# A change to a kernel

A Trainium2 kernel in Tile for eight cores. Each change is traced through the code before it is run; then its result is given, and at the end why.

## The inputs

From the reference program:

~~~python
kernel_name = 'mk_prb_d1_jaxref_r4_f7141c'
~~~

The reference program's inputs, by name, type and shape, before any split over the cores:

~~~text
L0_attn_input_tensor: bfloat16 [8, 512, 256]
L0_attn_ln_gamma: bfloat16 [256]
L0_attn_ln_beta: bfloat16 [256]
L0_attn_W_in: bfloat16 [256, 1160]
L0_attn_b_in: bfloat16 [1160]
L0_attn_A_log: bfloat16 [8]
L0_attn_D_skip: bfloat16 [8]
L0_attn_dt_bias: bfloat16 [8]
L0_attn_W_out: bfloat16 [512, 256]
L0_attn_b_out: bfloat16 [256]
L0_ffn_Wq: bfloat16 [256, 256]
L0_ffn_bq: bfloat16 [256]
L0_ffn_Wk: bfloat16 [256, 256]
L0_ffn_bk: bfloat16 [256]
L0_ffn_Wv: bfloat16 [256, 256]
L0_ffn_bv: bfloat16 [256]
L0_ffn_Wo: bfloat16 [256, 256]
L0_ffn_bo: bfloat16 [256]
L0_ffn_router_w: bfloat16 [256, 1]
L0_ffn_router_b: bfloat16 [1]
L0_ffn_W1: bfloat16 [4, 256, 1024]
L0_ffn_b1: bfloat16 [4, 1024]
L0_ffn_W2: bfloat16 [4, 1024, 256]
L0_ffn_b2: bfloat16 [4, 256]
L0_ffn_ln1_g: bfloat16 [256]
L0_ffn_ln1_b: bfloat16 [256]
L0_ffn_ln2_g: bfloat16 [256]
L0_ffn_ln2_b: bfloat16 [256]
~~~

## The kernel

This version passes the check below.

~~~python
from concourse import bass, mybir
from concourse.bass import MemoryType
BF = mybir.dt.bfloat16
F32 = mybir.dt.float32
F16 = mybir.dt.float16
I32 = mybir.dt.int32
ACT = mybir.ActivationFunctionType
OP = mybir.AluOpType
AX = mybir.AxisListType
EPS = 1e-5
def input_shard_spec():
    return {"L0_attn_input_tensor": (("core_a", "core_b", "hbm"), None, None)}
def bc(ap, dim, n):
    s = list(ap.shape)
    return ap.unsqueeze(dim).broadcast_to(s[:dim] + [n] + s[dim:])
def kernel(tc, ins, outs):
    nc = tc.nc
    V, S, T, G = nc.vector, nc.scalar, nc.tensor, nc.gpsimd
    A = {k[8:]: v for k, v in ins.items() if k.startswith("L0_attn_")}
    F = {k[7:]: v for k, v in ins.items() if k.startswith("L0_ffn_")}
    x_in = A["input_tensor"]
    import contextlib
    es = contextlib.ExitStack()
    with es:
        cst = es.enter_context(tc.tile_pool(name="cst", bufs=1))
        es_a = contextlib.ExitStack()
        pha = es_a.enter_context(tc.tile_pool(name="pha", bufs=1))
        wk = es_a.enter_context(tc.tile_pool(name="wk", bufs=2))
        def ct(shape, dt, name):
            return cst.tile(shape, dt, name=name, tag=name)
        def at(shape, dt, name):
            return pha.tile(shape, dt, name=name, tag=name)
        x_sb = ct([128, 4, 256], BF, "x_sb")
        for tb in range(4):
            nc.sync.dma_start(out=x_sb[:, tb, :], in_=x_in[0, tb * 128:(tb + 1) * 128, :])
        def load_w(name, src, eng, kd, n):
            t = (at if name in ("win", "wq", "wkk", "wv", "wout") else ct)([128, kd, n], BF, name)
            eng.dma_start(out=t[:], in_=src.rearrange("(k p) n -> p k n", p=128))
            return t
        wq = load_w("wq", F["Wq"][:, :], nc.scalar, 2, 256)
        wkk = load_w("wkk", F["Wk"][:, :], nc.scalar, 2, 256)
        vr = ct([64, 128], BF, "vr")
        def row(r, src, n):
            nc.gpsimd.dma_start(out=vr[r:r + n, :], in_=src.rearrange("(r c) -> r c", c=128))
        row(0, A["ln_gamma"][:], 2)
        row(2, A["ln_beta"][:], 2)
        row(4, A["b_in"][1024:1152], 1)
        nc.gpsimd.dma_start(out=vr[5:6, 0:64], in_=A["b_in"][1088:1152].unsqueeze(0))
        nc.gpsimd.dma_start(out=vr[5:6, 64:128], in_=A["b_in"][1024:1088].unsqueeze(0))
        row(6, F["bq"][:], 2)
        row(8, F["bk"][:], 2)
        nc.gpsimd.dma_start(out=vr[10:42, :], in_=F["b1"].rearrange("e (r c) -> (e r) c", c=128))
        def bcast(name, src, n):
            t = ct([128, n], BF, name)
            nc.sync.dma_start(out=t[:], in_=bc(src, 0, 128))
            return t
        win = load_w("win", A["W_in"][:, :], nc.sync, 2, 1160)
        wv = load_w("wv", F["Wv"][:, :], nc.scalar, 2, 256)
        bin_b = bcast("bin_b", A["b_in"][:], 1160)
        dtb_b = bcast("dtb_b", A["dt_bias"][:], 8)
        alog_b = bcast("alog_b", A["A_log"][:], 8)
        dsk_b = bcast("dsk_b", A["D_skip"][:], 8)
        bv_b = bcast("bv_b", F["bv"][:], 256)
        wo = load_w("wo", F["Wo"][:, :], nc.sync, 2, 256)
        wout = load_w("wout", A["W_out"][:, :], nc.sync, 4, 256)
        bo_b = bcast("bo_b", F["bo"][:], 256)
        bout_b = bcast("bout_b", A["b_out"][:], 256)
        g1_b = bcast("g1_b", F["ln1_g"][:], 256)
        b1l_b = bcast("b1l_b", F["ln1_b"][:], 256)
        g2_b = bcast("g2_b", F["ln2_g"][:], 256)
        b2l_b = bcast("b2l_b", F["ln2_b"][:], 256)
        rw_b = bcast("rw_b", F["router_w"].rearrange("a b -> (a b)"), 256)
        rb_b = bcast("rb_b", F["router_b"][:], 1)
        b2_b = bcast("b2_b", F["b2"].rearrange("e n -> (e n)"), 1024)
        w1 = ct([128, 4, 2, 1024], BF, "w1")
        w2 = ct([128, 4, 8, 256], BF, "w2")
        for e in range(4):
            nc.sync.dma_start(out=w1[:, e], in_=F["W1"][e].rearrange("(k p) n -> p k n", p=128))
            nc.sync.dma_start(out=w2[:, e], in_=F["W2"][e].rearrange("(k p) n -> p k n", p=128))
        one_bf = ct([128, 128], BF, "one_bf")
        V.memset(one_bf[:], 1.0)
        one_h = ct([128, 128], F16, "one_h")
        V.memset(one_h[:], 1.0)
        ident = ct([128, 128], BF, "ident")
        G.affine_select(out=ident[:], in_=one_bf[:], pattern=[[-1, 128]], compare_op=OP.is_equal, fill=0.0, base=0, channel_multiplier=1)
        tri_bf = ct([128, 128], BF, "tri_bf")
        G.affine_select(out=tri_bf[:], in_=one_bf[:], pattern=[[1, 128]], compare_op=OP.is_ge, fill=0.0, base=0, channel_multiplier=-1)
        tri_h = ct([128, 128], F16, "tri_h")
        G.affine_select(out=tri_h[:], in_=one_h[:], pattern=[[1, 128]], compare_op=OP.is_ge, fill=0.0, base=0, channel_multiplier=-1)
        u_h = ct([128, 128], F16, "u_h")
        G.affine_select(out=u_h[:], in_=one_h[:], pattern=[[-1, 128]], compare_op=OP.is_gt, fill=0.0, base=0, channel_multiplier=1)
        hm = ct([128, 8], F32, "hm")
        V.memset(hm[:], 1.0)
        G.affine_select(out=hm[:], in_=hm[:], pattern=[[-16, 8]], compare_op=OP.is_ge, fill=0.0, base=0, channel_multiplier=1)
        G.affine_select(out=hm[:], in_=hm[:], pattern=[[16, 8]], compare_op=OP.is_ge, fill=0.0, base=15, channel_multiplier=-1)
        nhalf = ct([128, 8], F32, "nhalf")
        V.memset(nhalf[:], -0.5)
        def ln_stats(src, name, n):
            st = ct([128, n, 6], F32, name + "st")
            mv = ct([128, n, 2], F32, name + "mv")
            for i in range(n):
                V.bn_stats(out=st[:, i, :], in_=src(i))
            for i in range(n):
                V.bn_aggr(out=mv[:, i, :], in_=st[:, i, :])
            return mv
        psA = es_a.enter_context(tc.tile_pool(name="psA", bufs=2, space=MemoryType.PSUM))
        psS = es_a.enter_context(tc.tile_pool(name="psS", bufs=2, space=MemoryType.PSUM))
        psO = es_a.enter_context(tc.tile_pool(name="psO", bufs=2, space=MemoryType.PSUM))
        def pA(dt=F32, n=512):
            return psA.tile([128, n], dt, name="pA", tag="pA")
        mv = ln_stats(lambda i: x_sb[:, i, :], "x", 4)
        rs = ct([128, 8], F32, "rs")
        ve = ct([128, 8], F32, "ve")
        V.tensor_scalar(out=ve[:, 0:4], in0=mv[:, :, 1], scalar1=EPS, scalar2=None, op0=OP.add)
        V.scalar_tensor_tensor(out=ve[:, 4:8], in0=ve[:, 0:4], scalar=EPS, in1=mv[:, :, 1], op0=OP.mult, op1=OP.add)
        G.tensor_tensor(out=rs[:], in0=ve[:], in1=nhalf[:], op=OP.pow)
        xn = ct([128, 4, 256], F32, "xn")
        xnb = at([128, 4, 256], BF, "xnb")
        nmb = at([128, 4, 256], BF, "nmb")
        for i in range(4):
            V.tensor_scalar(out=xnb[:, i, :], in0=x_sb[:, i, :], scalar1=mv[:, i, 0:1], scalar2=rs[:, i:i + 1], op0=OP.subtract, op1=OP.mult)
        for i in range(4):
            V.tensor_scalar(out=nmb[:, i, :], in0=x_sb[:, i, :], scalar1=mv[:, i, 0:1], scalar2=rs[:, 4 + i:5 + i], op0=OP.subtract, op1=OP.mult)
        for i in range(4):
            G.tensor_scalar(out=xn[:, i, :], in0=x_sb[:, i, :], scalar1=mv[:, i, 0:1], scalar2=rs[:, i:i + 1], op0=OP.subtract, op1=OP.mult)
        vc = ct([128, 64], F32, "vc")
        pt = pA(BF, 1024)
        T.transpose(pt[:, 0:42], vr[0:42, :], ident[0:42, 0:42])
        V.tensor_copy(out=vc[:, 0:42], in_=pt[:, 0:42])
        xT = at([128, 2, 512], BF, "xT")
        uT = at([128, 2, 512], BF, "uT")
        for kd in range(2):
            pt = pA(BF, 1024)
            for tb in range(4):
                T.transpose(pt[:, tb * 128:(tb + 1) * 128], xnb[:, tb, kd * 128:(kd + 1) * 128], ident[:])
            S.copy(out=xT[:, kd, :], in_=pt[:, 0:512])
        qT = at([128, 2, 512], BF, "qT")
        kT = at([128, 2, 512], BF, "kT")
        kz = [at([128, 512], BF, "kz%d" % h) for h in range(16)]
        vaug = at([128, 4, 16, 17], BF, "vaug")
        G.memset(vaug[:], 1.0)
        def proj_fm(dst, w, col, m):
            p = pA()
            for kd in range(2):
                T.matmul(p[:], lhsT=w[:, kd, m * 128:(m + 1) * 128], rhs=xT[:, kd, :], start=(kd == 0), stop=(kd == 1))
            return p
        for m in range(2):
            p = proj_fm(qT, wq, 6, m)
            V.tensor_scalar(out=qT[:, m, :], in0=p[:], scalar1=vc[:, 6 + m:7 + m], scalar2=0.25, op0=OP.add, op1=OP.mult)
            p = proj_fm(kT, wkk, 8, m)
            V.tensor_scalar(out=kT[:, m, :], in0=p[:], scalar1=vc[:, 8 + m:9 + m], scalar2=None, op0=OP.add)
            for h in range(m * 8, m * 8 + 8):
                V.tensor_scalar(out=kz[h][:], in0=kT[:, m, :], scalar1=hm[:, h % 8:h % 8 + 1], scalar2=None, op0=OP.mult)
        for kb in range(4):
            p = pA()
            for kd in range(2):
                T.matmul(p[:, 0:256], lhsT=xT[:, kd, kb * 128:(kb + 1) * 128], rhs=wv[:, kd, :], start=(kd == 0), stop=(kd == 1))
            V.tensor_tensor(out=vaug[:, kb, :, 0:16], in0=p[:, 0:256].rearrange("p (h d) -> p h d", d=16), in1=bv_b[:].rearrange("p (h d) -> p h d", d=16), op=OP.add)
        attn = ct([128, 4, 256], BF, "attn")
        o_sb = ct([128, 4, 16], F32, "o_rz")
        ptp = es_a.enter_context(tc.tile_pool(name="ptp", bufs=4))
        for half in range(2):
            o = [psO.tile([128, 16, 17], F32, name="o", tag="o") for _ in range(2)]
            for h in range(16):
                sc = psS.tile([128, 4, 256], F32, name="sc", tag="sc")
                for kb in range(4):
                    T.matmul(sc[:, kb, :], lhsT=kz[h][:, kb * 128:(kb + 1) * 128], rhs=qT[:, h // 8, half * 256:(half + 1) * 256], start=True, stop=True)
                pt = ptp.tile([128, 4, 256], BF, name="pt", tag="pt")
                S.activation(out=pt[:], in_=sc[:], func=ACT.Exp)
                for q in range(2):
                    for kb in range(4):
                        T.matmul(o[q][:, h, :], lhsT=pt[:, kb, q * 128:(q + 1) * 128], rhs=vaug[:, kb, h, :], start=(kb == 0), stop=(kb == 3))
            for q in range(2):
                qb = half * 2 + q
                V.reciprocal(out=o_sb[:, qb, :], in_=o[q][:, :, 16])
                V.tensor_tensor(out=attn[:, qb, :].rearrange("p (h d) -> p h d", d=16), in0=o[q][:, :, 0:16], in1=bc(o_sb[:, qb, :], 2, 16), op=OP.mult)
        for kd in range(2):
            pt = pA(BF, 1024)
            for tb in range(4):
                T.transpose(pt[:, tb * 128:(tb + 1) * 128], nmb[:, tb, kd * 128:(kd + 1) * 128], ident[:])
            V.tensor_scalar(out=uT[:, kd, :], in0=pt[:, 0:512], scalar1=vc[:, kd:kd + 1], scalar2=vc[:, 2 + kd:3 + kd], op0=OP.mult, op1=OP.add)
        wcb = at([128, 2, 128], BF, "wcb")
        G.tensor_copy(out=wcb[:, :, 0:64], in_=win[:, :, 1088:1152])
        G.tensor_copy(out=wcb[:, :, 64:128], in_=win[:, :, 1024:1088])
        btm = at([128, 4, 128], BF, "btm")
        G.memset(btm[:], 0.0)
        dtp = ct([128, 4, 8], F32, "dtp")
        dbias = ct([128, 8], F32, "dbias")
        V.tensor_tensor(out=dbias[:], in0=bin_b[:, 1152:1160], in1=dtb_b[:], op=OP.add)
        for tb in range(4):
            p = pA()
            for kd in range(2):
                T.matmul(p[:, 0:136], lhsT=uT[:, kd, tb * 128:(tb + 1) * 128], rhs=win[:, kd, 1024:1160], start=(kd == 0), stop=(kd == 1))
            V.tensor_tensor(out=dtp[:, tb, :], in0=p[:, 128:136], in1=dbias[:], op=OP.add)
            V.tensor_tensor(out=btm[:, tb, 0:64], in0=p[:, 0:64], in1=bin_b[:, 1024:1088], op=OP.add)
        dab = ct([128, 32], F32, "dab")
        dtv = ct([128, 4, 8], F32, "dtv")
        dtf = dtp[:].rearrange("p a b -> p (a b)")
        V.scalar_tensor_tensor(out=dab[:], in0=dtf, scalar=-1.0, in1=dtf, op0=OP.mult, op1=OP.min)
        S.activation(out=dab[:], in_=dab[:], func=ACT.Exp)
        S.activation(out=dab[:], in_=dab[:], func=ACT.Ln, bias=1.0)
        V.scalar_tensor_tensor(out=dtv[:].rearrange("p a b -> p (a b)"), in0=dtf, scalar=0.0, in1=dab[:], op0=OP.max, op1=OP.add)
        aneg = ct([128, 8], F32, "aneg")
        S.activation(out=aneg[:], in_=alog_b[:], func=ACT.Exp)
        dta = ct([128, 4, 8], F16, "dta")
        dtt = ct([128, 4, 8], F32, "dtt")
        V.tensor_tensor(out=dtt[:], in0=dtv[:], in1=bc(aneg[:], 1, 4), op=OP.mult)
        V.tensor_scalar(out=dta[:], in0=dtt[:], scalar1=-1.0, scalar2=-60000.0, op0=OP.mult, op1=OP.max)
        pd = pA()
        dflat = dta[:].rearrange("p a b -> p (a b)")
        T.matmul(pd[:, 0:32], lhsT=tri_h[:], rhs=dflat, start=True, stop=True)
        T.matmul(pd[:, 32:64], lhsT=u_h[:], rhs=dflat, start=True, stop=True)
        T.matmul(pd[:, 64:96], lhsT=one_h[:], rhs=dflat, start=True, stop=True)
        dec = ct([128, 3, 4, 8], F32, "dec")
        S.activation(out=dec[:].rearrange("p a b c -> p (a b c)"), in_=pd[:, 0:96], func=ACT.Exp)
        bT = at([128, 512], BF, "bT")
        cT = at([128, 512], BF, "cT")
        G.memset(bT[64:128, :], 0.0)
        p = pA()
        for kd in range(2):
            T.matmul(p[:], lhsT=win[:, kd, 1024:1152], rhs=uT[:, kd, :], start=(kd == 0), stop=(kd == 1))
        V.tensor_scalar(out=bT[0:64, :], in0=p[0:64, :], scalar1=vc[0:64, 4:5], scalar2=None, op0=OP.add)
        p = pA()
        for kd in range(2):
            T.matmul(p[:], lhsT=wcb[:, kd, :], rhs=uT[:, kd, :], start=(kd == 0), stop=(kd == 1))
        V.tensor_scalar(out=cT[:], in0=p[:], scalar1=vc[:, 5:6], scalar2=None, op0=OP.add)
        xs = at([128, 4, 512], BF, "xs")
        sz = at([128, 4, 512], BF, "sz")
        dtx = at([128, 4, 512], BF, "dtx")
        dtxe = at([128, 4, 512], BF, "dtxe")
        xd = at([128, 4, 512], BF, "xd")
        ded = ct([128, 4, 8], F32, "ded")
        V.tensor_tensor(out=ded[:], in0=dec[:, 1], in1=dtv[:], op=OP.mult)
        def hv(ap):
            return ap.rearrange("p (h d) -> p h d", d=64)
        for tb in range(4):
            p = pA()
            for kd in range(2):
                T.matmul(p[:], lhsT=uT[:, kd, tb * 128:(tb + 1) * 128], rhs=win[:, kd, 512:1024], start=(kd == 0), stop=(kd == 1))
            V.tensor_tensor(out=xs[:, tb, :], in0=p[:], in1=bin_b[:, 512:1024], op=OP.add)
            V.tensor_tensor(out=hv(dtx[:, tb, :]), in0=hv(xs[:, tb, :]), in1=bc(dtv[:, tb, :], 2, 64), op=OP.mult)
            G.tensor_tensor(out=hv(dtxe[:, tb, :]), in0=hv(xs[:, tb, :]), in1=bc(ded[:, tb, :], 2, 64), op=OP.mult)
            G.tensor_tensor(out=hv(xd[:, tb, :]), in0=hv(xs[:, tb, :]), in1=bc(dsk_b[:], 2, 64), op=OP.mult)
        for tb in range(4):
            p = pA()
            for kd in range(2):
                T.matmul(p[:], lhsT=uT[:, kd, tb * 128:(tb + 1) * 128], rhs=win[:, kd, 0:512], start=(kd == 0), stop=(kd == 1))
            zt = wk.tile([128, 512], BF, name="zt", tag="zt")
            th = wk.tile([128, 512], BF, name="th", tag="th")
            V.tensor_tensor(out=zt[:], in0=p[:], in1=bin_b[:, 0:512], op=OP.add)
            S.activation(out=th[:], in_=zt[:], func=ACT.Tanh, scale=0.5)
            V.scalar_tensor_tensor(out=sz[:, tb, :], in0=th[:], scalar=1.0, in1=zt[:], op0=OP.add, op1=OP.mult)
        yT = at([128, 4, 512], BF, "yT")
        st_bf = None
        st_f = None
        for c in range(4):
            cs = slice(c * 128, (c + 1) * 128)
            pg = pA()
            T.matmul(pg[:, 0:128], lhsT=bT[:, cs], rhs=cT[:, cs], start=True, stop=True)
            gm = wk.tile([128, 128], BF, name="gm", tag="gm")
            V.tensor_tensor(out=gm[:], in0=pg[:, 0:128], in1=tri_bf[:], op=OP.mult)
            dr = wk.tile([128, 8, 128], F16, name="dr", tag="dr")
            G.tensor_tensor(out=dr[:], in0=bc(tri_h[:], 1, 8), in1=bc(dta[:, c, :], 2, 128), op=OP.mult)
            L = wk.tile([128, 8, 128], BF, name="L", tag="L")
            for hh in range(2):
                pl = pA()
                T.matmul(pl[:], lhsT=u_h[:], rhs=dr[:, hh * 4:hh * 4 + 4, :].rearrange("p a b -> p (a b)"), start=True, stop=True)
                S.activation(out=L[:, hh * 4:hh * 4 + 4, :].rearrange("p a b -> p (a b)"), in_=pl[:], func=ACT.Exp)
            M = wk.tile([128, 8, 128], BF, name="M", tag="M")
            V.tensor_tensor(out=M[:], in0=L[:], in1=bc(gm[:], 1, 8), op=OP.mult)
            py = pA()
            for h in range(8):
                T.matmul(py[:, h * 64:(h + 1) * 64], lhsT=M[:, h, :], rhs=dtx[:, c, h * 64:(h + 1) * 64], start=True, stop=True)
            y = wk.tile([128, 512], BF, name="y", tag="y")
            V.tensor_tensor(out=y[:], in0=py[:], in1=xd[:, c, :], op=OP.add)
            if c > 0:
                pi = pA()
                T.matmul(pi[:], lhsT=cT[:, cs], rhs=st_bf[:], start=True, stop=True)
                yi = wk.tile([128, 512], BF, name="yi", tag="yi")
                V.tensor_tensor(out=hv(yi[:]), in0=hv(pi[:]), in1=bc(dec[:, 0, c, :], 2, 64), op=OP.mult)
                V.tensor_tensor(out=y[:], in0=y[:], in1=yi[:], op=OP.add)
            V.tensor_tensor(out=y[:], in0=y[:], in1=sz[:, c, :], op=OP.mult)
            pt = pA(BF, 1024)
            for j in range(4):
                T.transpose(pt[:, j * 128:(j + 1) * 128], y[:, j * 128:(j + 1) * 128], ident[:])
            V.tensor_scalar(out=yT[:, :, cs], in0=pt[:, 0:512].rearrange("p (j t) -> p j t", j=4), scalar1=0.5, scalar2=None, op0=OP.mult)
            if c < 3:
                ps = pA()
                T.matmul(ps[:], lhsT=btm[:, c, :], rhs=dtxe[:, c, :], start=True, stop=True)
                nf = wk.tile([128, 512], F32, name="st_f", tag="st_f")
                nb = wk.tile([128, 512], BF, name="st_bf", tag="st_bf")
                if st_f is None:
                    V.tensor_copy(out=nf[:], in_=ps[:])
                else:
                    tmp = wk.tile([128, 512], F32, name="sttmp", tag="sttmp")
                    G.tensor_tensor(out=hv(tmp[:]), in0=hv(st_f[:]), in1=bc(dec[:, 2, c, :], 2, 64), op=OP.mult)
                    V.tensor_tensor(out=nf[:], in0=tmp[:], in1=ps[:], op=OP.add)
                G.tensor_copy(out=nb[:], in_=nf[:])
                st_f, st_bf = nf, nb
        base = ct([128, 4, 256], F32, "base")
        xx = at([128, 4, 256], F32, "xx")
        G.tensor_tensor(out=xx[:], in0=x_sb[:], in1=xn[:], op=OP.add)
        G.tensor_tensor(out=xx[:], in0=xx[:], in1=bc(bout_b[:], 1, 4), op=OP.add)
        for tb in range(4):
            p = pA()
            for j in range(4):
                T.matmul(p[:, 0:256], lhsT=yT[:, j, tb * 128:(tb + 1) * 128], rhs=wout[:, j, :], start=(j == 0), stop=(j == 3))
            V.tensor_tensor(out=base[:, tb, :], in0=p[:, 0:256], in1=xx[:, tb, :], op=OP.add)
        es_a.close()
        phb = es.enter_context(tc.tile_pool(name="phb", bufs=1))
        def bt(shape, dt, name):
            return phb.tile(shape, dt, name=name, tag=name)
        psB = es.enter_context(tc.tile_pool(name="psB", bufs=4, space=MemoryType.PSUM))
        def pB(dt=F32, n=512):
            return psB.tile([128, n], dt, name="pB", tag="pB")
        aT = bt([128, 2, 512], BF, "aT")
        xo = bt([128, 4, 256], F32, "xo")
        G.tensor_tensor(out=xo[:], in0=xn[:], in1=bc(bo_b[:], 1, 4), op=OP.add)
        r1 = bt([128, 4, 256], F32, "r1")
        for tb in range(4):
            pt = pB(BF, 1024)
            for kd in range(2):
                T.transpose(pt[:, kd * 128:(kd + 1) * 128], attn[:, tb, kd * 128:(kd + 1) * 128], ident[:])
            V.tensor_copy(out=aT[:, :, tb * 128:(tb + 1) * 128], in_=pt[:, 0:256].rearrange("p (k t) -> p k t", k=2))
            p = pB()
            for kd in range(2):
                T.matmul(p[:, 0:256], lhsT=aT[:, kd, tb * 128:(tb + 1) * 128], rhs=wo[:, kd, :], start=(kd == 0), stop=(kd == 1))
            V.tensor_tensor(out=r1[:, tb, :], in0=p[:, 0:256], in1=xo[:, tb, :], op=OP.add)
        def layernorm(src, gam, bet, dst, name):
            m = ln_stats(lambda i: src[:, i, :], name, 4)
            v2 = ct([128, 4], F32, name + "ve")
            r = ct([128, 4], F32, name + "rs")
            V.tensor_scalar(out=v2[:], in0=m[:, :, 1], scalar1=EPS, scalar2=None, op0=OP.add)
            G.tensor_tensor(out=r[:], in0=v2[:], in1=nhalf[:, 0:4], op=OP.pow)
            for i in range(4):
                V.tensor_scalar(out=dst[:, i, :], in0=src[:, i, :], scalar1=m[:, i, 0:1], scalar2=r[:, i:i + 1], op0=OP.subtract, op1=OP.mult)
                V.tensor_tensor(out=dst[:, i, :], in0=dst[:, i, :], in1=gam[:], op=OP.mult)
                V.tensor_tensor(out=dst[:, i, :], in0=dst[:, i, :], in1=bet[:], op=OP.add)
        x1 = bt([128, 4, 256], F32, "x1")
        layernorm(r1, g1_b, b1l_b, x1, "l1")
        x1b = bt([128, 4, 256], BF, "x1b")
        V.tensor_copy(out=x1b[:], in_=x1[:])
        x1T = bt([128, 2, 512], BF, "x1T")
        for tb in range(4):
            pt = pB(BF, 1024)
            for kd in range(2):
                T.transpose(pt[:, kd * 128:(kd + 1) * 128], x1b[:, tb, kd * 128:(kd + 1) * 128], ident[:])
            V.tensor_copy(out=x1T[:, :, tb * 128:(tb + 1) * 128], in_=pt[:, 0:256].rearrange("p (k t) -> p k t", k=2))
        keys = ct([128, 4], F32, "keys")
        kj = bt([128, 4, 256], F32, "kj")
        V.tensor_tensor(out=kj[:], in0=x1[:], in1=bc(rw_b[:], 1, 4), op=OP.mult)
        V.tensor_reduce(out=keys[:], in_=kj[:], axis=AX.X, op=OP.add)
        V.tensor_scalar(out=keys[:], in0=keys[:], scalar1=rb_b[:, 0:1], scalar2=None, op0=OP.add)
        ki = ct([128, 4], I32, "ki")
        kf = ct([128, 4], F32, "kf")
        gt = ct([128, 4], F32, "gt")
        V.tensor_copy(out=ki[:], in_=keys[:])
        V.tensor_copy(out=kf[:], in_=ki[:])
        V.tensor_tensor(out=gt[:], in0=kf[:], in1=keys[:], op=OP.is_gt)
        V.tensor_tensor(out=kf[:], in0=kf[:], in1=gt[:], op=OP.subtract)
        V.tensor_copy(out=ki[:], in_=kf[:])
        V.tensor_scalar(out=ki[:], in0=ki[:], scalar1=3, scalar2=None, op0=OP.bitwise_and)
        V.tensor_copy(out=kf[:], in_=ki[:])
        msk = ct([128, 4, 4], F32, "msk")
        for e in range(4):
            V.tensor_scalar(out=msk[:, e, :], in0=kf[:], scalar1=float(e), scalar2=None, op0=OP.is_equal)
        acc = bt([128, 4, 256], F32, "acc")
        hp = es.enter_context(tc.tile_pool(name="hp", bufs=2))
        for e in range(4):
            hT = hp.tile([128, 8, 512], BF, name="hT", tag="hT")
            for f in range(8):
                p = pB()
                for kd in range(2):
                    T.matmul(p[:], lhsT=w1[:, e, kd, f * 128:(f + 1) * 128], rhs=x1T[:, kd, :], start=(kd == 0), stop=(kd == 1))
                col = vc[:, 10 + e * 8 + f:11 + e * 8 + f]
                if f % 2:
                    S.activation(out=hT[:, f, :], in_=p[:], func=ACT.Relu, bias=col)
                else:
                    V.tensor_scalar(out=hT[:, f, :], in0=p[:], scalar1=col, scalar2=0.0, op0=OP.add, op1=OP.max)
            for tb in range(4):
                p = pB()
                for f in range(8):
                    T.matmul(p[:, 0:256], lhsT=hT[:, f, tb * 128:(tb + 1) * 128], rhs=w2[:, e, f, :], start=(f == 0), stop=(f == 7))
                src = x1 if e == 0 else acc
                V.scalar_tensor_tensor(out=acc[:, tb, :], in0=p[:, 0:256], scalar=msk[:, e, tb:tb + 1], in1=src[:, tb, :], op0=OP.mult, op1=OP.add)
                V.scalar_tensor_tensor(out=acc[:, tb, :], in0=b2_b[:, e * 256:(e + 1) * 256], scalar=msk[:, e, tb:tb + 1], in1=acc[:, tb, :], op0=OP.mult, op1=OP.add)
        y2 = bt([128, 4, 256], F32, "y2")
        layernorm(acc, g2_b, b2l_b, y2, "l2")
        mine = ct([128, 4, 256], BF, "mine")
        V.tensor_tensor(out=mine[:], in0=y2[:], in1=base[:], op=OP.add)
        every = ct([128, 8, 4, 256], BF, "every")
        ev = every[:].rearrange("p r t d -> p r (t d)")
        with tc.collective(replica_groups=[list(range(8))], shared_outs=[ev], sems=1) as cc:
            (recv,) = cc.sems
            inc = cc.remote_dma_broadcast_einops(ev, mine[:].rearrange("p t d -> p (t d)"), remote_sem=recv, repeat="R p f -> S p R f")
            cc.wait_inc(recv, inc, acquire=[ev])
        for r in range(8):
            nc.sync.dma_start(out=outs[0][r].rearrange("(t p) d -> p t d", p=128), in_=every[:, r])
~~~

## The check

Each version is built for the chip and then run in the instruction-level simulator with its race detector on. The run must end, and the outputs must be finite and agree with the reference within bounds. A version can fail by a data race, a semaphore race, a deadlock, NaN or inf, wrong values, a read of memory that it has not written, or a refusal by the build. The simulator fills memory that was never written with NaN and refuses most reads of bytes that still belong to an earlier tile. Tile gives a tile its slot at its first write; tiles of one tag take their slots in the order in which the code first writes them, while other ready work may be reordered; a deadlock over slots is found when the kernel is built.

## Change 1, to the kernel above

~~~diff
--- before.py
+++ after.py
@@ -31,34 +31,36 @@
         def at(shape, dt, name):
             return pha.tile(shape, dt, name=name, tag=name)
         x_sb = ct([128, 4, 256], BF, "x_sb")
-        for tb in range(4):
-            nc.sync.dma_start(out=x_sb[:, tb, :], in_=x_in[0, tb * 128:(tb + 1) * 128, :])
         def load_w(name, src, eng, kd, n):
             t = (at if name in ("win", "wq", "wkk", "wv", "wout") else ct)([128, kd, n], BF, name)
             eng.dma_start(out=t[:], in_=src.rearrange("(k p) n -> p k n", p=128))
             return t
+        for tb in range(4):
+            (nc.sync if tb % 2 == 0 else nc.scalar).dma_start(out=x_sb[:, tb, :], in_=x_in[0, tb * 128:(tb + 1) * 128, :])
         wq = load_w("wq", F["Wq"][:, :], nc.scalar, 2, 256)
         wkk = load_w("wkk", F["Wk"][:, :], nc.scalar, 2, 256)
         vr = ct([64, 128], BF, "vr")
         def row(r, src, n):
-            nc.gpsimd.dma_start(out=vr[r:r + n, :], in_=src.rearrange("(r c) -> r c", c=128))
+            nc.sync.dma_start(out=vr[r:r + n, :], in_=src.rearrange("(r c) -> r c", c=128))
         row(0, A["ln_gamma"][:], 2)
         row(2, A["ln_beta"][:], 2)
-        row(4, A["b_in"][1024:1152], 1)
-        nc.gpsimd.dma_start(out=vr[5:6, 0:64], in_=A["b_in"][1088:1152].unsqueeze(0))
-        nc.gpsimd.dma_start(out=vr[5:6, 64:128], in_=A["b_in"][1024:1088].unsqueeze(0))
         row(6, F["bq"][:], 2)
         row(8, F["bk"][:], 2)
-        nc.gpsimd.dma_start(out=vr[10:42, :], in_=F["b1"].rearrange("e (r c) -> (e r) c", c=128))
+        row(4, A["b_in"][1024:1152], 1)
+        nc.sync.dma_start(out=vr[5:6, 0:64], in_=A["b_in"][1088:1152].unsqueeze(0))
+        nc.sync.dma_start(out=vr[5:6, 64:128], in_=A["b_in"][1024:1088].unsqueeze(0))
+        nc.sync.dma_start(out=vr[10:42, :], in_=F["b1"].rearrange("e (r c) -> (e r) c", c=128))
         def bcast(name, src, n):
             t = ct([128, n], BF, name)
             nc.sync.dma_start(out=t[:], in_=bc(src, 0, 128))
             return t
-        win = load_w("win", A["W_in"][:, :], nc.sync, 2, 1160)
+        win = at([128, 2, 1160], BF, "win")
+        nc.scalar.dma_start(out=win[:, :, 1024:1160], in_=A["W_in"][:, 1024:1160].rearrange("(k p) n -> p k n", p=128))
         wv = load_w("wv", F["Wv"][:, :], nc.scalar, 2, 256)
-        bin_b = bcast("bin_b", A["b_in"][:], 1160)
+        nc.scalar.dma_start(out=win[:, :, 0:1024], in_=A["W_in"][:, 0:1024].rearrange("(k p) n -> p k n", p=128))
         dtb_b = bcast("dtb_b", A["dt_bias"][:], 8)
         alog_b = bcast("alog_b", A["A_log"][:], 8)
+        bin_b = bcast("bin_b", A["b_in"][:], 1160)
         dsk_b = bcast("dsk_b", A["D_skip"][:], 8)
         bv_b = bcast("bv_b", F["bv"][:], 256)
         wo = load_w("wo", F["Wo"][:, :], nc.sync, 2, 256)
@@ -93,6 +95,9 @@
         V.memset(hm[:], 1.0)
         G.affine_select(out=hm[:], in_=hm[:], pattern=[[-16, 8]], compare_op=OP.is_ge, fill=0.0, base=0, channel_multiplier=1)
         G.affine_select(out=hm[:], in_=hm[:], pattern=[[16, 8]], compare_op=OP.is_ge, fill=0.0, base=15, channel_multiplier=-1)
+        sqj = ct([128, 8], F32, "sqj")
+        V.memset(sqj[:], 1.0)
+        S.activation(out=sqj[:], in_=sqj[:], func=ACT.Sqrt)
         nhalf = ct([128, 8], F32, "nhalf")
         V.memset(nhalf[:], -0.5)
         def ln_stats(src, name, n):
@@ -113,7 +118,8 @@
         ve = ct([128, 8], F32, "ve")
         V.tensor_scalar(out=ve[:, 0:4], in0=mv[:, :, 1], scalar1=EPS, scalar2=None, op0=OP.add)
         V.scalar_tensor_tensor(out=ve[:, 4:8], in0=ve[:, 0:4], scalar=EPS, in1=mv[:, :, 1], op0=OP.mult, op1=OP.add)
-        G.tensor_tensor(out=rs[:], in0=ve[:], in1=nhalf[:], op=OP.pow)
+        S.activation(out=ve[:], in_=ve[:], func=ACT.Sqrt)
+        V.reciprocal(out=rs[:], in_=ve[:])
         xn = ct([128, 4, 256], F32, "xn")
         xnb = at([128, 4, 256], BF, "xnb")
         nmb = at([128, 4, 256], BF, "nmb")
@@ -121,8 +127,6 @@
             V.tensor_scalar(out=xnb[:, i, :], in0=x_sb[:, i, :], scalar1=mv[:, i, 0:1], scalar2=rs[:, i:i + 1], op0=OP.subtract, op1=OP.mult)
         for i in range(4):
             V.tensor_scalar(out=nmb[:, i, :], in0=x_sb[:, i, :], scalar1=mv[:, i, 0:1], scalar2=rs[:, 4 + i:5 + i], op0=OP.subtract, op1=OP.mult)
-        for i in range(4):
-            G.tensor_scalar(out=xn[:, i, :], in0=x_sb[:, i, :], scalar1=mv[:, i, 0:1], scalar2=rs[:, i:i + 1], op0=OP.subtract, op1=OP.mult)
         vc = ct([128, 64], F32, "vc")
         pt = pA(BF, 1024)
         T.transpose(pt[:, 0:42], vr[0:42, :], ident[0:42, 0:42])
@@ -134,54 +138,11 @@
             for tb in range(4):
                 T.transpose(pt[:, tb * 128:(tb + 1) * 128], xnb[:, tb, kd * 128:(kd + 1) * 128], ident[:])
             S.copy(out=xT[:, kd, :], in_=pt[:, 0:512])
-        qT = at([128, 2, 512], BF, "qT")
-        kT = at([128, 2, 512], BF, "kT")
-        kz = [at([128, 512], BF, "kz%d" % h) for h in range(16)]
-        vaug = at([128, 4, 16, 17], BF, "vaug")
-        G.memset(vaug[:], 1.0)
-        def proj_fm(dst, w, col, m):
-            p = pA()
-            for kd in range(2):
-                T.matmul(p[:], lhsT=w[:, kd, m * 128:(m + 1) * 128], rhs=xT[:, kd, :], start=(kd == 0), stop=(kd == 1))
-            return p
-        for m in range(2):
-            p = proj_fm(qT, wq, 6, m)
-            V.tensor_scalar(out=qT[:, m, :], in0=p[:], scalar1=vc[:, 6 + m:7 + m], scalar2=0.25, op0=OP.add, op1=OP.mult)
-            p = proj_fm(kT, wkk, 8, m)
-            V.tensor_scalar(out=kT[:, m, :], in0=p[:], scalar1=vc[:, 8 + m:9 + m], scalar2=None, op0=OP.add)
-            for h in range(m * 8, m * 8 + 8):
-                V.tensor_scalar(out=kz[h][:], in0=kT[:, m, :], scalar1=hm[:, h % 8:h % 8 + 1], scalar2=None, op0=OP.mult)
-        for kb in range(4):
-            p = pA()
-            for kd in range(2):
-                T.matmul(p[:, 0:256], lhsT=xT[:, kd, kb * 128:(kb + 1) * 128], rhs=wv[:, kd, :], start=(kd == 0), stop=(kd == 1))
-            V.tensor_tensor(out=vaug[:, kb, :, 0:16], in0=p[:, 0:256].rearrange("p (h d) -> p h d", d=16), in1=bv_b[:].rearrange("p (h d) -> p h d", d=16), op=OP.add)
-        attn = ct([128, 4, 256], BF, "attn")
-        o_sb = ct([128, 4, 16], F32, "o_rz")
-        ptp = es_a.enter_context(tc.tile_pool(name="ptp", bufs=4))
-        for half in range(2):
-            o = [psO.tile([128, 16, 17], F32, name="o", tag="o") for _ in range(2)]
-            for h in range(16):
-                sc = psS.tile([128, 4, 256], F32, name="sc", tag="sc")
-                for kb in range(4):
-                    T.matmul(sc[:, kb, :], lhsT=kz[h][:, kb * 128:(kb + 1) * 128], rhs=qT[:, h // 8, half * 256:(half + 1) * 256], start=True, stop=True)
-                pt = ptp.tile([128, 4, 256], BF, name="pt", tag="pt")
-                S.activation(out=pt[:], in_=sc[:], func=ACT.Exp)
-                for q in range(2):
-                    for kb in range(4):
-                        T.matmul(o[q][:, h, :], lhsT=pt[:, kb, q * 128:(q + 1) * 128], rhs=vaug[:, kb, h, :], start=(kb == 0), stop=(kb == 3))
-            for q in range(2):
-                qb = half * 2 + q
-                V.reciprocal(out=o_sb[:, qb, :], in_=o[q][:, :, 16])
-                V.tensor_tensor(out=attn[:, qb, :].rearrange("p (h d) -> p h d", d=16), in0=o[q][:, :, 0:16], in1=bc(o_sb[:, qb, :], 2, 16), op=OP.mult)
         for kd in range(2):
             pt = pA(BF, 1024)
             for tb in range(4):
                 T.transpose(pt[:, tb * 128:(tb + 1) * 128], nmb[:, tb, kd * 128:(kd + 1) * 128], ident[:])
             V.tensor_scalar(out=uT[:, kd, :], in0=pt[:, 0:512], scalar1=vc[:, kd:kd + 1], scalar2=vc[:, 2 + kd:3 + kd], op0=OP.mult, op1=OP.add)
-        wcb = at([128, 2, 128], BF, "wcb")
-        G.tensor_copy(out=wcb[:, :, 0:64], in_=win[:, :, 1088:1152])
-        G.tensor_copy(out=wcb[:, :, 64:128], in_=win[:, :, 1024:1088])
         btm = at([128, 4, 128], BF, "btm")
         G.memset(btm[:], 0.0)
         dtp = ct([128, 4, 8], F32, "dtp")
@@ -193,6 +154,8 @@
                 T.matmul(p[:, 0:136], lhsT=uT[:, kd, tb * 128:(tb + 1) * 128], rhs=win[:, kd, 1024:1160], start=(kd == 0), stop=(kd == 1))
             V.tensor_tensor(out=dtp[:, tb, :], in0=p[:, 128:136], in1=dbias[:], op=OP.add)
             V.tensor_tensor(out=btm[:, tb, 0:64], in0=p[:, 0:64], in1=bin_b[:, 1024:1088], op=OP.add)
+        aneg = ct([128, 8], F32, "aneg")
+        S.activation(out=aneg[:], in_=alog_b[:], func=ACT.Exp)
         dab = ct([128, 32], F32, "dab")
         dtv = ct([128, 4, 8], F32, "dtv")
         dtf = dtp[:].rearrange("p a b -> p (a b)")
@@ -200,8 +163,6 @@
         S.activation(out=dab[:], in_=dab[:], func=ACT.Exp)
         S.activation(out=dab[:], in_=dab[:], func=ACT.Ln, bias=1.0)
         V.scalar_tensor_tensor(out=dtv[:].rearrange("p a b -> p (a b)"), in0=dtf, scalar=0.0, in1=dab[:], op0=OP.max, op1=OP.add)
-        aneg = ct([128, 8], F32, "aneg")
-        S.activation(out=aneg[:], in_=alog_b[:], func=ACT.Exp)
         dta = ct([128, 4, 8], F16, "dta")
         dtt = ct([128, 4, 8], F32, "dtt")
         V.tensor_tensor(out=dtt[:], in0=dtv[:], in1=bc(aneg[:], 1, 4), op=OP.mult)
@@ -213,27 +174,60 @@
         T.matmul(pd[:, 64:96], lhsT=one_h[:], rhs=dflat, start=True, stop=True)
         dec = ct([128, 3, 4, 8], F32, "dec")
         S.activation(out=dec[:].rearrange("p a b c -> p (a b c)"), in_=pd[:, 0:96], func=ACT.Exp)
+        qT = at([128, 2, 512], BF, "qT")
+        kT = at([128, 2, 512], BF, "kT")
+        kz = [at([128, 512], BF, "kz%d" % h) for h in range(16)]
+        vaug = at([128, 4, 16, 17], BF, "vaug")
+        G.memset(vaug[:], 1.0)
+        def proj_fm(w, m):
+            p = pA()
+            for kd in range(2):
+                T.matmul(p[:], lhsT=w[:, kd, m * 128:(m + 1) * 128], rhs=xT[:, kd, :], start=(kd == 0), stop=(kd == 1))
+            return p
+        def do_kz(h):
+            V.tensor_scalar(out=kz[h][:], in0=kT[:, h // 8, :], scalar1=hm[:, h % 8:h % 8 + 1], scalar2=None, op0=OP.mult)
+        def do_q(m):
+            p = proj_fm(wq, m)
+            V.tensor_scalar(out=qT[:, m, :], in0=p[:], scalar1=vc[:, 6 + m:7 + m], scalar2=0.25, op0=OP.add, op1=OP.mult)
+        def do_k(m):
+            p = proj_fm(wkk, m)
+            V.tensor_scalar(out=kT[:, m, :], in0=p[:], scalar1=vc[:, 8 + m:9 + m], scalar2=None, op0=OP.add)
+        def do_v(kb):
+            p = pA()
+            for kd in range(2):
+                T.matmul(p[:, 0:256], lhsT=xT[:, kd, kb * 128:(kb + 1) * 128], rhs=wv[:, kd, :], start=(kd == 0), stop=(kd == 1))
+            V.tensor_tensor(out=vaug[:, kb, :, 0:16], in0=p[:, 0:256].rearrange("p (h d) -> p h d", d=16), in1=bv_b[:].rearrange("p (h d) -> p h d", d=16), op=OP.add)
+        do_q(0)
+        do_k(0)
+        for h in range(3):
+            do_kz(h)
+        fill = []
+        wcb = at([128, 2, 128], BF, "wcb")
+        G.tensor_copy(out=wcb[:, :, 0:64], in_=win[:, :, 1088:1152])
+        G.tensor_copy(out=wcb[:, :, 64:128], in_=win[:, :, 1024:1088])
         bT = at([128, 512], BF, "bT")
         cT = at([128, 512], BF, "cT")
         G.memset(bT[64:128, :], 0.0)
-        p = pA()
-        for kd in range(2):
-            T.matmul(p[:], lhsT=win[:, kd, 1024:1152], rhs=uT[:, kd, :], start=(kd == 0), stop=(kd == 1))
-        V.tensor_scalar(out=bT[0:64, :], in0=p[0:64, :], scalar1=vc[0:64, 4:5], scalar2=None, op0=OP.add)
-        p = pA()
-        for kd in range(2):
-            T.matmul(p[:], lhsT=wcb[:, kd, :], rhs=uT[:, kd, :], start=(kd == 0), stop=(kd == 1))
-        V.tensor_scalar(out=cT[:], in0=p[:], scalar1=vc[:, 5:6], scalar2=None, op0=OP.add)
+        def do_bc():
+            p = pA()
+            for kd in range(2):
+                T.matmul(p[:], lhsT=win[:, kd, 1024:1152], rhs=uT[:, kd, :], start=(kd == 0), stop=(kd == 1))
+            V.tensor_scalar(out=bT[0:64, :], in0=p[0:64, :], scalar1=vc[0:64, 4:5], scalar2=None, op0=OP.add)
+            p = pA()
+            for kd in range(2):
+                T.matmul(p[:], lhsT=wcb[:, kd, :], rhs=uT[:, kd, :], start=(kd == 0), stop=(kd == 1))
+            V.tensor_scalar(out=cT[:], in0=p[:], scalar1=vc[:, 5:6], scalar2=None, op0=OP.add)
         xs = at([128, 4, 512], BF, "xs")
         sz = at([128, 4, 512], BF, "sz")
         dtx = at([128, 4, 512], BF, "dtx")
         dtxe = at([128, 4, 512], BF, "dtxe")
         xd = at([128, 4, 512], BF, "xd")
         ded = ct([128, 4, 8], F32, "ded")
-        V.tensor_tensor(out=ded[:], in0=dec[:, 1], in1=dtv[:], op=OP.mult)
         def hv(ap):
             return ap.rearrange("p (h d) -> p h d", d=64)
-        for tb in range(4):
+        def do_xs(tb):
+            if tb == 0:
+                V.tensor_tensor(out=ded[:], in0=dec[:, 1], in1=dtv[:], op=OP.mult)
             p = pA()
             for kd in range(2):
                 T.matmul(p[:], lhsT=uT[:, kd, tb * 128:(tb + 1) * 128], rhs=win[:, kd, 512:1024], start=(kd == 0), stop=(kd == 1))
@@ -241,7 +235,7 @@
             V.tensor_tensor(out=hv(dtx[:, tb, :]), in0=hv(xs[:, tb, :]), in1=bc(dtv[:, tb, :], 2, 64), op=OP.mult)
             G.tensor_tensor(out=hv(dtxe[:, tb, :]), in0=hv(xs[:, tb, :]), in1=bc(ded[:, tb, :], 2, 64), op=OP.mult)
             G.tensor_tensor(out=hv(xd[:, tb, :]), in0=hv(xs[:, tb, :]), in1=bc(dsk_b[:], 2, 64), op=OP.mult)
-        for tb in range(4):
+        def do_z(tb):
             p = pA()
             for kd in range(2):
                 T.matmul(p[:], lhsT=uT[:, kd, tb * 128:(tb + 1) * 128], rhs=win[:, kd, 0:512], start=(kd == 0), stop=(kd == 1))
@@ -251,61 +245,141 @@
             S.activation(out=th[:], in_=zt[:], func=ACT.Tanh, scale=0.5)
             V.scalar_tensor_tensor(out=sz[:, tb, :], in0=th[:], scalar=1.0, in1=zt[:], op0=OP.add, op1=OP.mult)
         yT = at([128, 4, 512], BF, "yT")
-        st_bf = None
-        st_f = None
-        for c in range(4):
+        ss = {"bf": None, "f": None}
+        drs = {}
+        def do_dr(c):
+            drs[c] = wk.tile([128, 8, 128], F16, name="dr", tag="dr")
+            G.tensor_tensor(out=drs[c][:], in0=bc(tri_h[:], 1, 8), in1=bc(dta[:, c, :], 2, 128), op=OP.mult)
+        gms = {}
+        Ls = {}
+        Ms = {}
+        ys = {}
+        def do_gm(c):
             cs = slice(c * 128, (c + 1) * 128)
             pg = pA()
             T.matmul(pg[:, 0:128], lhsT=bT[:, cs], rhs=cT[:, cs], start=True, stop=True)
-            gm = wk.tile([128, 128], BF, name="gm", tag="gm")
-            V.tensor_tensor(out=gm[:], in0=pg[:, 0:128], in1=tri_bf[:], op=OP.mult)
-            dr = wk.tile([128, 8, 128], F16, name="dr", tag="dr")
-            G.tensor_tensor(out=dr[:], in0=bc(tri_h[:], 1, 8), in1=bc(dta[:, c, :], 2, 128), op=OP.mult)
-            L = wk.tile([128, 8, 128], BF, name="L", tag="L")
-            for hh in range(2):
-                pl = pA()
-                T.matmul(pl[:], lhsT=u_h[:], rhs=dr[:, hh * 4:hh * 4 + 4, :].rearrange("p a b -> p (a b)"), start=True, stop=True)
-                S.activation(out=L[:, hh * 4:hh * 4 + 4, :].rearrange("p a b -> p (a b)"), in_=pl[:], func=ACT.Exp)
-            M = wk.tile([128, 8, 128], BF, name="M", tag="M")
-            V.tensor_tensor(out=M[:], in0=L[:], in1=bc(gm[:], 1, 8), op=OP.mult)
+            gms[c] = wk.tile([128, 128], BF, name="gm", tag="gm")
+            V.tensor_tensor(out=gms[c][:], in0=pg[:, 0:128], in1=tri_bf[:], op=OP.mult)
+        def do_L(c, hh):
+            if hh == 0:
+                Ls[c] = wk.tile([128, 8, 128], BF, name="L", tag="L")
+                Ms[c] = wk.tile([128, 8, 128], BF, name="M", tag="M")
+            L, M = Ls[c], Ms[c]
+            pl = pA()
+            T.matmul(pl[:], lhsT=u_h[:], rhs=drs[c][:, hh * 4:hh * 4 + 4, :].rearrange("p a b -> p (a b)"), start=True, stop=True)
+            S.activation(out=L[:, hh * 4:hh * 4 + 4, :].rearrange("p a b -> p (a b)"), in_=pl[:], func=ACT.Exp)
+            V.tensor_tensor(out=M[:, hh * 4:hh * 4 + 4, :], in0=L[:, hh * 4:hh * 4 + 4, :], in1=bc(gms[c][:], 1, 4), op=OP.mult)
+        def do_y(c):
             py = pA()
             for h in range(8):
-                T.matmul(py[:, h * 64:(h + 1) * 64], lhsT=M[:, h, :], rhs=dtx[:, c, h * 64:(h + 1) * 64], start=True, stop=True)
-            y = wk.tile([128, 512], BF, name="y", tag="y")
-            V.tensor_tensor(out=y[:], in0=py[:], in1=xd[:, c, :], op=OP.add)
+                T.matmul(py[:, h * 64:(h + 1) * 64], lhsT=Ms[c][:, h, :], rhs=dtx[:, c, h * 64:(h + 1) * 64], start=True, stop=True)
+            ys[c] = wk.tile([128, 512], BF, name="y", tag="y")
+            V.tensor_tensor(out=ys[c][:], in0=py[:], in1=xd[:, c, :], op=OP.add)
+        def do_inter(c):
+            y = ys[c]
             if c > 0:
                 pi = pA()
-                T.matmul(pi[:], lhsT=cT[:, cs], rhs=st_bf[:], start=True, stop=True)
+                T.matmul(pi[:], lhsT=cT[:, c * 128:(c + 1) * 128], rhs=ss["bf"][:], start=True, stop=True)
                 yi = wk.tile([128, 512], BF, name="yi", tag="yi")
                 V.tensor_tensor(out=hv(yi[:]), in0=hv(pi[:]), in1=bc(dec[:, 0, c, :], 2, 64), op=OP.mult)
                 V.tensor_tensor(out=y[:], in0=y[:], in1=yi[:], op=OP.add)
             V.tensor_tensor(out=y[:], in0=y[:], in1=sz[:, c, :], op=OP.mult)
+        def do_yT(c):
             pt = pA(BF, 1024)
             for j in range(4):
-                T.transpose(pt[:, j * 128:(j + 1) * 128], y[:, j * 128:(j + 1) * 128], ident[:])
-            V.tensor_scalar(out=yT[:, :, cs], in0=pt[:, 0:512].rearrange("p (j t) -> p j t", j=4), scalar1=0.5, scalar2=None, op0=OP.mult)
-            if c < 3:
-                ps = pA()
-                T.matmul(ps[:], lhsT=btm[:, c, :], rhs=dtxe[:, c, :], start=True, stop=True)
-                nf = wk.tile([128, 512], F32, name="st_f", tag="st_f")
-                nb = wk.tile([128, 512], BF, name="st_bf", tag="st_bf")
-                if st_f is None:
-                    V.tensor_copy(out=nf[:], in_=ps[:])
-                else:
-                    tmp = wk.tile([128, 512], F32, name="sttmp", tag="sttmp")
-                    G.tensor_tensor(out=hv(tmp[:]), in0=hv(st_f[:]), in1=bc(dec[:, 2, c, :], 2, 64), op=OP.mult)
-                    V.tensor_tensor(out=nf[:], in0=tmp[:], in1=ps[:], op=OP.add)
-                G.tensor_copy(out=nb[:], in_=nf[:])
-                st_f, st_bf = nf, nb
+                T.transpose(pt[:, j * 128:(j + 1) * 128], ys[c][:, j * 128:(j + 1) * 128], ident[:])
+            V.tensor_scalar(out=yT[:, :, c * 128:(c + 1) * 128], in0=pt[:, 0:512].rearrange("p (j t) -> p j t", j=4), scalar1=0.5, scalar2=None, op0=OP.mult)
+        def do_state(c):
+            ps = pA()
+            T.matmul(ps[:], lhsT=btm[:, c, :], rhs=dtxe[:, c, :], start=True, stop=True)
+            nf = wk.tile([128, 512], F32, name="st_f", tag="st_f")
+            nb = wk.tile([128, 512], BF, name="st_bf", tag="st_bf")
+            if ss["f"] is None:
+                V.tensor_copy(out=nf[:], in_=ps[:])
+            else:
+                tmp = wk.tile([128, 512], F32, name="sttmp", tag="sttmp")
+                G.tensor_tensor(out=hv(tmp[:]), in0=hv(ss["f"][:]), in1=bc(dec[:, 2, c, :], 2, 64), op=OP.mult)
+                V.tensor_tensor(out=nf[:], in0=tmp[:], in1=ps[:], op=OP.add)
+            G.tensor_copy(out=nb[:], in_=nf[:])
+            ss["f"], ss["bf"] = nf, nb
         base = ct([128, 4, 256], F32, "base")
         xx = at([128, 4, 256], F32, "xx")
-        G.tensor_tensor(out=xx[:], in0=x_sb[:], in1=xn[:], op=OP.add)
-        G.tensor_tensor(out=xx[:], in0=xx[:], in1=bc(bout_b[:], 1, 4), op=OP.add)
-        for tb in range(4):
+        def do_xn(i):
+            G.tensor_scalar(out=xn[:, i, :], in0=x_sb[:, i, :], scalar1=mv[:, i, 0:1], scalar2=rs[:, i:i + 1], op0=OP.subtract, op1=OP.mult)
+        def do_xx(i):
+            G.tensor_tensor(out=xx[:, i, :], in0=x_sb[:, i, :], in1=xn[:, i, :], op=OP.add)
+            G.tensor_tensor(out=xx[:, i, :], in0=xx[:, i, :], in1=bout_b[:], op=OP.add)
+        def do_base(tb):
             p = pA()
             for j in range(4):
                 T.matmul(p[:, 0:256], lhsT=yT[:, j, tb * 128:(tb + 1) * 128], rhs=wout[:, j, :], start=(j == 0), stop=(j == 3))
             V.tensor_tensor(out=base[:, tb, :], in0=p[:, 0:256], in1=xx[:, tb, :], op=OP.add)
+        f = fill.append
+        f(lambda: (do_q(1), do_k(1), do_dr(0)))
+        f(lambda: do_bc())
+        for c in range(4):
+            f(lambda c=c: do_xs(c))
+            if c == 0:
+                f(lambda: do_gm(0))
+            f(lambda c=c: (do_z(c), do_xn(c)))
+            if c > 0:
+                f(lambda c=c: do_gm(c))
+            f(lambda c=c: do_L(c, 0))
+            f(lambda c=c: (do_L(c, 1), do_dr(c + 1) if c < 3 else None))
+            f(lambda c=c: do_y(c))
+            f(lambda c=c: do_inter(c))
+            f(lambda c=c: (do_yT(c), do_xx(c)))
+            if c < 3:
+                f(lambda c=c: do_state(c))
+            f(lambda c=c: do_base(c))
+        attn = ct([128, 4, 256], BF, "attn")
+        o_sb = ct([128, 4, 16], F32, "o_rz")
+        ptp = es_a.enter_context(tc.tile_pool(name="ptp", bufs=4))
+        nfill = len(fill)
+        done = 0
+        prev = None
+        def do_pv(half, h, o, pt):
+            for q in range(2):
+                for kb in range(4):
+                    T.matmul(o[q][:, h, :], lhsT=pt[:, kb, q * 128:(q + 1) * 128], rhs=vaug[:, kb, h, :], start=(kb == 0), stop=(kb == 3))
+            if h == 15:
+                for q in range(2):
+                    qb = half * 2 + q
+                    V.reciprocal(out=o_sb[:, qb, :], in_=o[q][:, :, 16])
+                    V.tensor_tensor(out=attn[:, qb, :].rearrange("p (h d) -> p h d", d=16), in0=o[q][:, :, 0:16], in1=bc(o_sb[:, qb, :], 2, 16), op=OP.mult)
+        for half in range(2):
+            o = [psO.tile([128, 16, 17], F32, name="o", tag="o") for _ in range(2)]
+            for h in range(16):
+                if half == 0 and h + 3 < 16:
+                    do_kz(h + 3)
+                sc = psS.tile([128, 4, 256], F32, name="sc", tag="sc")
+                for kb in range(4):
+                    T.matmul(sc[:, kb, :], lhsT=kz[h][:, kb * 128:(kb + 1) * 128], rhs=qT[:, h // 8, half * 256:(half + 1) * 256], start=True, stop=True)
+                pt = ptp.tile([128, 4, 256], BF, name="pt", tag="pt")
+                S.activation(out=pt[:], in_=sc[:], func=ACT.Exp)
+                ci = half * 16 + h
+                if ci < 4:
+                    do_v(ci)
+                if prev is not None and ci >= 4:
+                    if isinstance(prev, list):
+                        for a in prev:
+                            do_pv(*a)
+                        prev = None
+                if ci < 4:
+                    prev = (prev or []) + [(half, h, o, pt)]
+                else:
+                    if prev is not None:
+                        for a in prev:
+                            do_pv(*a)
+                    prev = None
+                    do_pv(half, h, o, pt)
+                want = min(nfill, ((ci + 1) * nfill + 29) // 30)
+                while done < want:
+                    fill[done]()
+                    done += 1
+        while done < nfill:
+            fill[done]()
+            done += 1
         es_a.close()
         phb = es.enter_context(tc.tile_pool(name="phb", bufs=1))
         def bt(shape, dt, name):
~~~

### Trace

1. The hunks in order.
- x_sb loads alternate between `nc.sync` and `nc.scalar`.
- The `vr` rows move from gpsimd to sync and are reordered; `win` arrives in two column pieces; `bin_b` moves down.
- New `sqj` [128,8] F32 with a Sqrt.
- `rs` comes from ScalarE Sqrt in place on `ve`, then `V.reciprocal`, instead of Pool pow.
- `xn` writes move from the prologue into `do_xn`.
- The uT/dt/dec section goes ahead of attention; `aneg` goes ahead of `dab`.
- q/k/v projections, masked keys and state-space stages become closures; 41 entries in `fill` are interleaved with the attention loop.
- `L`/`M` are produced in halves, `xx` per block.
- PV matmuls for the first four heads are deferred through `prev`; pools `psA`, `psS`, `psO`, `ptp`, `wk` keep their bufs.

2. Loads. `vr` rows: 0:2, 2:4, 6:8, 8:10, 4, 5 in two halves, 10:42. Rows 0..41 are all written before `T.transpose(pt[:, 0:42], vr[0:42, :], ...)`. Could the move to sync require a cast? The Trainium skill says casting is only for GpSimd-issued DMAs. `b_in` already goes through sync into BF in `bcast`, so it is BF. For `ln_gamma`, `ln_beta`, `bq`, `bk` and `b1` the list of inputs gives bfloat16, and every sibling (`bv`, `bo`, `ln1_g`, `b2`, `router_w`) is loaded through sync into BF. No printed line points to a different dtype.

3. `win` pieces: columns 1024:1160 and 0:1024 add up to 1160 with no gap. Both views are [128, 2, n] on each side. Readers use 1024:1160, 1024:1152, 512:1024, 0:512 and the wcb copies 1088:1152 and 1024:1088, all covered. The partition is dim 0 on the SBUF side. Closed.

4. `rs`. `S.activation(out=ve[:], in_=ve[:], func=ACT.Sqrt)` reads all eight columns, written by the two V instructions above it. `V.reciprocal(out=rs[:], in_=ve[:])` then gives 1/sqrt for 0:4 and 4:8, which is pow -0.5. All operands are F32 SBUF. `sqj` is memset to 1.0 before its Sqrt. Sqrt error is tens of ULP in fp32, about 1e-6 relative, well below BF rounding. Could the router's floor flip a token? Only if a key lies that close to an integer (or a BF rounding flips and shifts it); possible but improbable. `nhalf` is still written for `layernorm`.

5. `xn` now has later writers. Does any read precede them? `do_xx(c)` sits in the yT entry of chunk c; `do_xn(c)` sits in the z entry of chunk c, earlier in `fill`. The phase-B read in `xo` follows `es_a.close()`, after all fills. Each c from 0 to 3 is covered. Closed by `f(lambda c=c: (do_z(c), do_xn(c)))`.

6. Fill count: 2 + 10 + 10 + 10 + 9 = 41 (c=3 lacks state). `want` at ci=0: (41+29)//30 = 2; ci=1: 111//30 = 3; ci=2: 152//30 = 5; ci=3: 193//30 = 6; ci=15: 685//30 = 22; ci=29: 1259//30 = 41. All run before `es_a.close()`, and the trailing while loop is empty. Late binding: loop entries use `c=c`; `f` is rebound by `for f in range(8)` only after the list is consumed.

7. Masked keys. Before the loop kz 0,1,2 exist. At h=0 kz 3 is written, at h=5 kz 8, at h=12 kz 15. kz 8 reads `kT[:, 1, :]`, written by `do_k(1)` in fill 0 at ci=0. `qT[:, 1, :]` is first read at h=8. `vaug` blocks 0..3 are written at ci=0..3, and the first PV is traced at ci=4. Every read follows its writer in trace order.

8. State-space order for chunk 0: dr(0) and bc in fills 0 and 1, then xs, gm, z, L0, L1 with dr(1), y, inter, yT, state, base. `ded` is written inside `do_xs(0)` before `dtxe`. `gms[0]` exists before `do_L(0,0)`; each M half reads only its own L half, with gm broadcast to [128,4,128]. `do_y` reads both halves after L1. For c=1, `do_inter(1)` reads `ss["bf"]` from state(0), and state(1) follows it, so chunk c sees state c-1. At c=3, inter reads state(2). `base[:, c]` uses `yT[:, :, c block]` and `xx[:, c]`, both just written. The 0.5 scale and dec indices are unchanged.

9. `wk` slots, bufs 2. `st_f`: the new tile is first written from `tmp`, after `tmp` has been made from the previous one. `dr(c+1)` follows the last read of dr(c). gm, L, M and y of chunk c are finished before chunk c+2 asks for the slot. `st_bf(c)` is written after `do_inter(c)` has read the earlier one. No cycle.

10. Suspicion: `ptp` has bufs=4 and four tiles are held by `prev`. At ci=4 the exp into the fifth `pt` is traced before `do_pv` of the first. Does that lock? The fifth tile takes its slot at the exp, which must wait for the release of pt0, dependent on pt0's eight PV matmuls. These need `pt0`, `vaug` and `o`, none of which depends on the fifth exp. On TensorE, what precedes them is `sc` of ci=4, whose slot comes from sc of ci=2, freed by exp 2, already possible. So the PV of pt0 is ready work that may be placed before the blocked exp; tag order constrains only first writes of `pt`. After pt0 is released the exp proceeds, and PV of ci=4 comes later. The later-traced `sc` of ci=6 waits on exp 4, but lies behind those PVs. No cycle.

11. The `prev` logic at ci=4: the list of four is drained, `prev = None`, the second test is skipped, then `do_pv(0, 4, ...)`. At ci=5 and after `prev` is None. Thus each (half, h) is multiplied exactly once. `h == 15` closes each half at ci=15 and ci=31, with its own `o` passed as an argument. The half-1 `o` tiles are first written at ci=16, after the reciprocals of half 0 are traced.

12. PSUM. Banks: pA 2 x 1, sc 2 x 2 (4096 bytes), o 2 x 1 (1088 bytes) = 8. Within one `o` bank, groups for different h run one after another, kb 0 to 3, so a start clears only bits of groups already finished. Fills use `pA` only, in another bank. Each pA tile is consumed inside its closure, so two slots suffice. The `pd` tile is read by exp before the projections take the slots.

13. Engine legality: Pool touches no PSUM in `do_dr`, `do_xn`, `do_xx`, the wcb copies or `tmp`, all of which are SBUF. SBUF growth is 32 bytes per partition for `sqj` before padding.

14. Weighing: the riskiest new access is the fifth `pt` write at ci=4. It closes because `do_pv` on the held tiles needs nothing from that exp and may be placed ahead of it. The remaining doubt is a routing flip from the new square root; it does not follow from printed lines. The version is forecast to pass.

Verdict before the run: it passes the check (chance of passing: 86 in 100).

### Result

The version passed the check.

## Why change 1 passed

A near version read memory that it had not written, or went out of bounds:

~~~text
concourse.bass_interp.WorkerFailure: Worker process crashed during simulation: 1 (exit code 1), 2 (exit code 1), 3 (exit code 1), 4 (exit code 1), 5 (exit code 1), 6 (exit code 1), 7 (exit code 1), 8 (exit code 1)
Worker 1 raised RuntimeError: Attempt to read data for sbuf tensor kz11_311 (id: 71) accessed memory that's uninitialized
(The other workers' errors are in this exception's `raised`, and on stderr.)
~~~

From that version to this one:

~~~diff
--- before.py
+++ after.py
@@ -203,6 +203,4 @@
             do_kz(h)
         fill = []
-        for h in range(3, 8):
-            fill.append(lambda h=h: do_kz(h))
         wcb = at([128, 2, 128], BF, "wcb")
         G.tensor_copy(out=wcb[:, :, 0:64], in_=win[:, :, 1088:1152])
@@ -318,11 +316,10 @@
             V.tensor_tensor(out=base[:, tb, :], in0=p[:, 0:256], in1=xx[:, tb, :], op=OP.add)
         f = fill.append
-        f(lambda: (do_q(1), do_dr(0)))
-        f(lambda: (do_k(1), do_kz(8)))
-        f(lambda: (do_bc(), do_kz(9)))
+        f(lambda: (do_q(1), do_k(1), do_dr(0)))
+        f(lambda: do_bc())
         for c in range(4):
-            f(lambda c=c: (do_xs(c), do_kz(10 + c)))
+            f(lambda c=c: do_xs(c))
             if c == 0:
-                f(lambda: (do_gm(0), do_kz(14), do_kz(15)))
+                f(lambda: do_gm(0))
             f(lambda c=c: (do_z(c), do_xn(c)))
             if c > 0:
@@ -354,4 +351,6 @@
             o = [psO.tile([128, 16, 17], F32, name="o", tag="o") for _ in range(2)]
             for h in range(16):
+                if half == 0 and h + 3 < 16:
+                    do_kz(h + 3)
                 sc = psS.tile([128, 4, 256], F32, name="sc", tag="sc")
                 for kb in range(4):
~~~

Head h's score matmul reads `kz[h]`, so the tile must be written earlier in the code. That was easiest to break here, because the other work moved into `fill`, which is paced by `want` rather than by need. The line that keeps it right is `if half == 0 and h + 3 < 16: do_kz(h + 3)`. With `for h in range(3): do_kz(h)` ahead of the loop, every mask from kz 3 on is made three heads early. `kz[8]` is made at h=5 from `kT[:, 1, :]`, which `do_k(1)` wrote in the first fill entry, at the end of ci=0.

The near version put the masks into `fill`, which then had 47 entries. Entries 0 to 4 made kz 3 to 7, and `do_kz(10 + c)` for c=1, which makes kz11, sat in entry 18 of a count from 0. At the end of ci=10, `want` is (11*47+29)//30 = 18, so entries 0 to 17 had run. Head 11 then read `kz[11]`; its writer came only at the end of ci=11, where `want` is 19. The message names `kz11_311` as uninitialized. The deciding rule comes from the code and that message: a read must follow its writer in code order. Tile cannot order a read behind a write that the code issues later.

On a chip. No chip run of this version is shown, and a pass in the simulator leaves that open.

The trace in hindsight. The forecast was right. Step 7 decided it: kz 3 at h=0, kz 8 at h=5 and kz 15 at h=12 recount correctly, as do the 41 entries of step 6. Step 10's slot argument also holds, and the build found no deadlock.

Step 4's "about 1e-6 relative" is low for the worst case: the Trainium skill (ScalarE: Activation LUTs) measures up to 58 ULP for sqrt on inputs in [1,2), near 7e-6 at 2^-23 each, still far below BF rounding.

Step 12 is loose where it says that `pd` is read "before the projections take the slots": with two `pA` slots only the tile reusing `pd`'s slot must wait.

The result settles step 4's routing doubt for these inputs.

To carry over. When producers are moved into a work list drained at a computed pace, compute for each entry the trip at whose end it runs and compare it with the trip that first reads its tile; a producer that would come too late can be tied to the loop index.
